# A change to a kernel

A Trainium2 kernel in Tile for eight cores. Each change is traced through the code before it is run; then its result is given, and at the end why.

## The inputs

From the reference program:

~~~python
kernel_name = 'mk_adaln_d1_jaxref_r4_08ee38'
~~~

The reference program's inputs, by name, type and shape, before any split over the cores:

~~~text
L0_attn_x: bfloat16 [4, 1024, 256]
L0_attn_wq: bfloat16 [256, 256]
L0_attn_bq: bfloat16 [256]
L0_attn_wk: bfloat16 [256, 256]
L0_attn_bk: bfloat16 [256]
L0_attn_wv: bfloat16 [256, 256]
L0_attn_bv: bfloat16 [256]
L0_attn_wg: bfloat16 [256, 256]
L0_attn_bg: bfloat16 [256]
L0_attn_wo: bfloat16 [256, 256]
L0_attn_bo: bfloat16 [256]
L0_attn_wd: bfloat16 [16, 256]
L0_attn_bd: bfloat16 [16]
L0_attn_gamma: bfloat16 [256]
L0_attn_beta: bfloat16 [256]
L0_ffn_norm_weight: bfloat16 [256]
L0_ffn_router_w: bfloat16 [8, 256]
L0_ffn_sw1: bfloat16 [256, 1024]
L0_ffn_sb1: bfloat16 [1024]
L0_ffn_sw2: bfloat16 [1024, 256]
L0_ffn_sb2: bfloat16 [256]
L0_ffn_ew1: bfloat16 [8, 256, 1024]
L0_ffn_eb1: bfloat16 [8, 1024]
L0_ffn_ew2: bfloat16 [8, 1024, 256]
L0_ffn_eb2: bfloat16 [8, 256]
L0_c: bfloat16 [4, 256]
L0_wmod: bfloat16 [256, 1536]
~~~

## The kernel

This version passes the check below. Parts that the changes do not touch are left out, as marked.

~~~python
import math
from contextlib import ExitStack
import ml_dtypes
import numpy as np
import concourse.bass as bass
import concourse.tile as tile
from concourse import mybir
from concourse.replica_groups import get_cc_xor_peer_info
from concourse.kernels.custom_comms.mesh import tile_mesh_allgather_device
F32 = mybir.dt.float32
BF = mybir.dt.bfloat16
I32 = mybir.dt.int32
U32 = mybir.dt.uint32
ACTF = mybir.ActivationFunctionType
ALU = mybir.AluOpType
AX = mybir.AxisListType
GROUPS = [list(range(8))]
# ... lines 18 to 21 left out
def input_shard_spec():
# ... lines 23 to 25 left out
    for n in ("bq", "bk", "bv", "bg", "bd", "gamma", "beta"):
        d["L0_attn_" + n] = ("hbm",)
    return d
def _tables():
    p = np.arange(128)
    pad = np.zeros((128, 2, 2, 4, 32), np.float32)
    blk = np.zeros((128, 4), np.float32)
    for g in range(2):
        for j in range(4):
            for d in range(16):
                f = 16 * (4 * g + j)
                pad[f + d, g, 0, j, d] = 1.0
                if d % 2 == 0:
                    pad[f + d + 1, g, 1, j, d] = -1.0
                else:
                    pad[f + d - 1, g, 1, j, d] = 1.0
    kone = np.zeros((128, 1), np.float32)
    cos = np.zeros((4, 32, 1024))
    sin = np.zeros((4, 32, 1024))
    inv = 1.0 / 10000.0 ** (np.arange(0, 16, 2) / 16.0)
    ang = np.arange(1024)[None, :] * np.concatenate([inv, inv])[:, None]
    cos[:, 0:16] = np.cos(ang)
    sin[:, 0:16] = np.sin(ang)
    cos[:, 16:18] = 1.0
    losel = np.zeros((128, 1), np.float32)
    for j in range(4):
# ... lines 52 to 58 stand in the diff
        [dlt, (128.0 - p)[:, None], kone, np.tile(np.arange(8.0), (128, 1)), dpos4, np.ones((128, 128)) / 16384.0], 1
    ).astype(np.float32)
    krow = (np.arange(1024)[None, :] - p[:, None]).astype(np.float32)
    return rope, small, f32t, krow
def kernel(tc, ins, outs):
    nc = tc.nc
    g_ = lambda n: ins["L0_" + n]
    out = outs[0]
    V, A, G, T = nc.vector, nc.scalar, nc.gpsimd, nc.tensor
    rope_np, small_np, f32_np, krow_np = _tables()
    rope_d = nc.inline_tensor(rope_np, name="tab_rope")
    small_d = nc.inline_tensor(small_np, name="tab_small")
    f32_d = nc.inline_tensor(f32_np, name="tab_f32")
    krow_d = nc.inline_tensor(krow_np, name="tab_krow")
    with (
        tc.tile_pool(name="const", bufs=1) as cp,
        tc.tile_pool(name="wts", bufs=1) as wp,
        tc.tile_pool(name="work", bufs=2) as sp,
        tc.tile_pool(name="psS", bufs=2, space=bass.MemoryType.PSUM) as psS,
        tc.tile_pool(name="psO", bufs=2, space=bass.MemoryType.PSUM) as psO,
        tc.tile_pool(name="psG", bufs=2, space=bass.MemoryType.PSUM) as psG,
        ExitStack() as stack,
    ):
        def gen(name, dtype=F32):
            return psG.tile([128, 512 if dtype == F32 else 1024], dtype, name=name, tag="gen")
        def big(name, dtype=F32):
            return psS.tile([128, 1024 if dtype == F32 else 2048], dtype, name=name, tag="S")
        pid = nc.sync.partition_id()
        par = pid & 1
        attn_scope = tc.tile_pool(name="attn", bufs=1)
        ap = attn_scope.__enter__()
        setup = tc.tile_pool(name="setup", bufs=1)
# ... lines 91 to 93 left out
        small = cp.tile([128, small_np.shape[1]], BF, name="small")
        f32t = cp.tile([128, f32_np.shape[1]], F32, name="f32t")
# ... lines 96 to 104 left out
        gbr = ap.tile([128, 2, 128], BF, name="gbr")
        def bcast(ap1d, n):
            return ap1d.unsqueeze(0).to_broadcast([n, ap1d.shape[0]])
        xflat = xf[:, :, :].rearrange("b t e -> (b t) e")
        A.preload_act_table_set("natural_log_exp_and_others")
        for i in range(4):
            nc.sync.dma_start(out=xt[:, 2 * i:2 * i + 2, :], in_=xflat[256 * i:256 * i + 256, :].rearrange("(t p) e -> p t e", p=128))
        A.dma_start(out=cT[:], in_=g_("c")[:, :].rearrange("o (k p) -> p (o k)", p=128))
        A.dma_start(out=wl[0][:], in_=g_("attn_wq")[:, :])
        A.dma_start(out=small[:], in_=small_d[:, :])
        A.dma_start(out=wl[1][:], in_=g_("attn_wk")[:, :])
        nc.sync.dma_start(out=wmodA[:], in_=g_("wmod")[:, 0:512].rearrange("(k p) n -> p k n", p=128))
        for i, n in enumerate(("bq", "bk")):
            nc.sync.dma_start(out=bqk[:, i:i + 1], in_=g_("attn_" + n)[:].unsqueeze(1))
# ... lines 119 to 127 left out
        nc.sync.dma_start(out=gbr[:, 0, :], in_=bcast(g_("attn_gamma")[:], 128))
        nc.sync.dma_start(out=gbr[:, 1, :], in_=bcast(g_("attn_beta")[:], 128))
        xo = cp.tile([128, 4, 256], BF, name="xo")
        nc.sync.dma_start(out=xo[:], in_=xflat[bass.ds(par * 512, 512), :].rearrange("(t p) e -> p t e", p=128))
        wol = cp.tile([128, 2, 2, 128], BF, name="wol")
        wo_v = g_("attn_wo")[:, :].rearrange("(t p) e -> p t e", p=128)
        for gg in range(2):
            off = par * 128 if gg == 0 else (1 - par) * 128
            nc.sync.dma_start(out=wol[:, :, gg, :], in_=wo_v[:, :, bass.ds(off, 128)])
        rwl = cp.tile([8, 256], BF, name="rwl")
        nc.sync.dma_start(out=rwl[:], in_=g_("ffn_router_w")[:, :])
        b1l = cp.tile([72, 128], BF, name="b1l")
        nc.sync.dma_start(out=b1l[0:64, :], in_=g_("ffn_eb1")[:, :].rearrange("e (j p) -> (e j) p", p=128))
        nc.sync.dma_start(out=b1l[64:72, :], in_=g_("ffn_sb1")[:].rearrange("(j p) -> j p", p=128))
        b2l = cp.tile([9, 256], BF, name="b2l")
        nc.sync.dma_start(out=b2l[0:8, :], in_=g_("ffn_eb2")[:, :])
        nc.sync.dma_start(out=b2l[8:9, :], in_=g_("ffn_sb2")[:].unsqueeze(0))
        nw = cp.tile([128, 256], BF, name="nw")
        nc.sync.dma_start(out=nw[:], in_=bcast(g_("ffn_norm_weight")[:], 128))
        bo = cp.tile([128, 256], BF, name="bo")
        nc.sync.dma_start(out=bo[:], in_=bcast(g_("attn_bo")[:], 128))
        w1 = wp.tile([128, 9, 2, 1024], BF, name="w1")
        w2 = wp.tile([128, 9, 8, 256], BF, name="w2")
        for e in [8] + list(range(8)):
            s1 = g_("ffn_sw1")[:, :] if e == 8 else g_("ffn_ew1")[e, :, :]
            s2 = g_("ffn_sw2")[:, :] if e == 8 else g_("ffn_ew2")[e, :, :]
            nc.sync.dma_start(out=w1[:, e, :, :], in_=s1.rearrange("(k p) n -> p k n", p=128))
            nc.sync.dma_start(out=w2[:, e, :, :], in_=s2.rearrange("(k p) n -> p k n", p=128))
        ident = small[:, 0:128]
# ... lines 157 to 162 stand in the diff
        iota8 = f32t[:, 9:17]
        dpos4 = f32t[:, 17:145]
        onesN = f32t[:, 145:273]
        cst = cp.tile([128, 8], F32, name="cst")
        for j, v in enumerate((1e-5, 1e-8, -5.0 * math.log(2.0), 1e-30, 1.0)):
            V.memset(cst[:, j:j + 1], v)
        EPS5, EPS8, B5LN2, TINY, ONE = (cst[:, j:j + 1] for j in range(5))
        kTm = [[ap.tile([128, 1024], BF, name=f"kTm{g}{j}") for j in range(4)] for g in range(2)]
        qaug = [ap.tile([128, 8, 4, 32], BF, name=f"qaug{g}") for g in range(2)]
        v1 = ap.tile([128, 8, 8, 17], BF, name="v1")
        for j in range(4):
            V.memset(kTm[0][j][:], 0.0)
        V.memset(qaug[0][:], 0.0)
        G.memset(v1[:, :, :, 16:17], 1.0)
        for j in range(4):
            G.memset(kTm[1][j][:], 0.0)
        G.memset(qaug[1][:], 0.0)
        def rsqrt_act(dst, src, eps, n, scale=1.0, tag="rs"):
            t = sp.tile([128, n], F32, name=tag, tag=tag)
            A.activation(t[:], src, ACTF.Ln, bias=eps, scale=scale)
            A.activation(dst, t[:], ACTF.Exp, scale=-0.5)
        def sigmoid_act(dst, src, n, tag):
            t = sp.tile([128, n], F32, name=tag, tag=tag)
            V.tensor_scalar(t[:], src, -1.0, 40.0, ALU.mult, ALU.min)
            A.activation(t[:], t[:], ACTF.Exp)
            A.activation(t[:], t[:], ACTF.Ln, bias=ONE)
            A.activation(dst, t[:], ACTF.Exp, scale=-1.0)
        WT = [ap.tile([128, 2, 512], BF, name=f"WT{i}") for i in range(2)]
        def make_WT(i):
            for k in range(2):
                pw = gen("pw")
                T.matmul(pw[:], wl[i][:, 128 * k:128 * k + 128], pad, start=True, stop=True)
                A.activation(WT[i][:, k, :], pw[:], ACTF.Copy)
# ... lines 196 to 201 left out
        sigmoid_act(sg[:], cT[:], 2, "sgc")
        def stats(hf):
            for t in range(4 * hf, 4 * hf + 4):
                V.bn_stats(stt[:, t, :], xt[:, t, :])
            for t in range(4 * hf, 4 * hf + 4):
                V.bn_aggr(mv[:, t, :], stt[:, t, :])
        def stats_r(hf):
            rsqrt_act(rstd[:, 4 * hf:4 * hf + 4], mv[:, 4 * hf:4 * hf + 4, 1], EPS5, 4, tag="rs1")
# ... lines 210 to 214 left out
        V.tensor_copy(scB[:], scT[:].unsqueeze(2).to_broadcast([128, 2, 128]))
# ... lines 216 to 218 left out
        pm = gen("pm")
        for ch in range(4):
            for k in range(2):
                T.matmul(pm[:, ch:ch + 1], wmodA[:, k, 128 * ch:128 * ch + 128], scT[:, k:k + 1], start=(ch == 0 and k == 0), stop=(k == 1), skip_group_check=True)
        for i in range(4):
            T.matmul(pm[:, 8 + 2 * i:10 + 2 * i], pad[:, 128 * i:128 * i + 128], bqk[:], start=False, stop=True, skip_group_check=True)
        sac = cp.tile([128, 4], F32, name="sac")
        V.tensor_copy(sac[:, 0:2], pm[:, 0:2])
        V.tensor_scalar(sac[:, 2:4], pm[:, 2:4], 1.0, None, ALU.add)
        bcol = cp.tile([128, 4, 2], F32, name="bcol")
        V.tensor_copy(bcol[:].rearrange("p a b -> p (a b)"), pm[:, 8:16])
        for g in range(2):
            V.tensor_tensor(bcol[:, 2 * g, 1:2], bcol[:, 2 * g, 1:2], kone, ALU.add)
        pv = gen("pv", BF)
        for k in range(2):
            for i in range(2):
                T.transpose(pv[:, 256 * k + 128 * i:256 * k + 128 * i + 128], wl[2 + i][:, 128 * k:128 * k + 128], ident)
            T.transpose(pv[:, 512 + 8 * k:520 + 8 * k], wdl[:, 128 * k:128 * k + 128], ident[0:8, 0:8])
# ... lines 237 to 241 left out
        for hf in range(2):
            for t in range(4 * hf, 4 * hf + 4):
                V.tensor_scalar(xh[:, t, :], xt[:, t, :], mv[:, t, 0:1], rstd[:, t:t + 1], ALU.subtract, ALU.mult)
            for k in range(2):
                px = gen("px", BF)
                for t in range(4):
                    T.transpose(px[:, 128 * t:128 * t + 128], xh[:, 4 * hf + t, 128 * k:128 * k + 128], ident)
                dst = hT[:, k, 512 * hf:512 * hf + 512]
                if k == 0:
                    A.activation(dst, px[:, 0:512], ACTF.Identity, scale=sac[:, 2 + k:3 + k], bias=sac[:, k:k + 1])
                else:
                    V.tensor_scalar(dst, px[:, 0:512], sac[:, 2 + k:3 + k], sac[:, k:k + 1], ALU.mult, ALU.add)
# ... lines 254 to 257 left out
        def proj_half(g, i, hf, fast):
            sl = slice(512 * hf, 512 * hf + 512)
            pp = big("pp") if fast else None
            pps = [pp[:, 0:512], pp[:, 512:1024]] if fast else [gen("pp0")[:], gen("pp1")[:]]
# ... lines 262 to 265 left out
            t2 = sp.tile([128, 512], BF, name="t2", tag="t2")
# ... lines 267 to 276 left out
            else:
# ... lines 278 to 282 left out
                src = t0 if fast else t1
# ... lines 284 to 288 left out
        def q_norm(g):
# ... lines 290 to 301 left out
            pr = sp.tile([128, 8, 4], F32, name="pr", tag="pr")
# ... lines 303 to 315 left out
        for k in range(2):
            for t in range(8):
                T.matmul(phx[:, k:k + 1], xh[:, t, 128 * k:128 * k + 128], ones_bf[:, 0:1], start=(t == 0 and k == 0), stop=(t == 7), skip_group_check=True)
# ... lines 319 to 321 left out
        V.tensor_tensor(hm[:], hm[:], sac[:, 0:2], ALU.add)
        V.tensor_copy(hmb[:], hm[:].unsqueeze(2).to_broadcast([128, 2, 128]))
        for hf in range(2):
            proj_half(0, 0, hf, True)
        pz = gen("pz")
        for k in range(2):
            T.matmul(pz[:, 0:8], hmb[:, k, :], wdT[:, k, :], start=(k == 0), stop=(k == 1))
        z = up.tile([128, 8], F32, name="z")
        V.tensor_tensor(z[:], pz[:, 0:8], bdr[:], ALU.add)
        pd = up.tile([128, 8], F32, name="pd")
        sigmoid_act(pd[:], z[:], 8, "sgz")
        A.activation(pd[:], pd[:], ACTF.Exp, scale=-8.0 * math.log(2.0), bias=B5LN2)
        ld = ap.tile([128, 8], F32, name="ld")
        A.activation(ld[:], pd[:], ACTF.Ln, scale=-1.0, bias=ONE)
        for hf in range(2):
            proj_half(0, 1, hf, True)
        Dh = ap.tile([128, 8, 128], BF, name="Dh")
        for h in range(8):
            (V if h == 0 else G).tensor_scalar(Dh[:, h, :], dpos4, ld[:, h:h + 1], None, ALU.mult)
        def v_half(hf):
            pvv = gen("pvv")
            for t4 in range(4):
                for k in range(2):
                    T.matmul(pvv[:, 128 * t4:128 * t4 + 128], hT[:, k, 512 * hf + 128 * t4:512 * hf + 128 * t4 + 128], WvgT[:, k, 0:128], start=(k == 0), stop=(k == 1), skip_group_check=True)
            V.tensor_tensor(
                v1[:, 4 * hf:4 * hf + 4, :, 0:16],
                pvv[:].rearrange("p (t h c) -> p t h c", t=4, c=16),
                brow[:, 0, :].rearrange("p (h c) -> p h c", c=16).unsqueeze(1).to_broadcast([128, 4, 8, 16]),
                ALU.add,
# ... lines 351 to 354 left out
        V.tensor_tensor(facl[:, 0:7, :], ld[:].unsqueeze(1).to_broadcast([128, 7, 8]), dlt.unsqueeze(2).to_broadcast([128, 7, 8]), ALU.mult)
        V.tensor_scalar(facl[:, 7, :], ld[:], d128, None, ALU.mult)
        fac = ap.tile([128, 8, 8], F32, name="fac")
        A.activation(fac[:], facl[:], ACTF.Exp)
        Dq = fac[:, 7, :]
        for hf in range(2):
# ... lines 361 to 365 left out
        def v_decay(g, d):
            n = 7 - d
            V.tensor_tensor(
                Vd[:, dbase[d]:dbase[d] + n, 4 * g:4 * g + 4, :],
                v1[:, d + 1:8, 4 * g:4 * g + 4, :],
                fac[:, d, 4 * g:4 * g + 4].unsqueeze(2).unsqueeze(1).to_broadcast([128, n, 4, 17]),
# ... lines 372 to 375 left out
        bc = cp.tile([128, 1024], F32, name="bc")
        gabo = cp.tile([128, 256], F32, name="gabo")
        def mod_rows(ch):
            pr = gen("pmr")
            for k in range(2):
                T.matmul(pr[:], scB[:, k, :], wmodB[:, k, 512 * ch:512 * ch + 512], start=(k == 0), stop=(k == 1))
            V.tensor_copy(bc[:, 512 * ch:512 * ch + 512], pr[:])
        def mod_floor():
            G.tensor_scalar(bc[:, 512:768], bc[:, 512:768], 1.0, None, ALU.add)
            for c0 in (0, 768):
                sgn = sp.tile([128, 256], F32, name="sgn", tag="sgn", bufs=1)
                v = bc[:, c0:c0 + 256]
                G.tensor_scalar(sgn[:], v, 0.0, 2.0, ALU.is_ge, ALU.mult)
                G.tensor_scalar(sgn[:], sgn[:], -1.0, None, ALU.add)
                G.tensor_tensor(v, v, sgn[:], ALU.mult)
                G.tensor_scalar(v, v, 0.25, None, ALU.max)
                G.tensor_tensor(v, v, sgn[:], ALU.mult)
            G.tensor_tensor(gabo[:], bc[:, 0:256], bo[:], ALU.mult)
        mod_rows(0)
        mod_rows(1)
        setup.__exit__(None, None, None)
        ptp = stack.enter_context(tc.tile_pool(name="pt", bufs=4, reuse_waits="tile"))
        krow = ptp.tile([128, 1024], F32, name="krow", bufs=1)
        nc.sync.dma_start(out=krow[:], in_=krow_d[:, :])
        gt = ap.tile([128, 8, 128], BF, name="gt")
        gz = ap.tile([128, 8, 128], BF, name="gz")
        ge = ap.tile([128, 8, 128], F32, name="ge")
        def g_half(hf):
            pg = gen("pgt")
            for t4 in range(4):
                for k in range(2):
                    T.matmul(pg[:, 128 * t4:128 * t4 + 128], hT[:, k, 512 * hf + 128 * t4:512 * hf + 128 * t4 + 128], WvgT[:, k, 128:256], start=(k == 0), stop=(k == 1), skip_group_check=True)
            V.tensor_tensor(gz[:, 4 * hf:4 * hf + 4, :], pg[:].rearrange("p (t c) -> p t c", t=4), brow[:, 1, :].unsqueeze(1).to_broadcast([128, 4, 128]), ALU.add)
            e = ge[:, 4 * hf:4 * hf + 4, :]
            V.tensor_scalar(e, gz[:, 4 * hf:4 * hf + 4, :], -1.0, 40.0, ALU.mult, ALU.min)
        def g_exp():
            A.activation(ge[:], ge[:], ACTF.Exp)
        def g_add():
# ... lines 414 to 421 stand in the diff
        xb = cp.tile([128, 4, 256], F32, name="xb")
        def consts_a():
            pwo = gen("pwo", BF)
            for gg in range(2):
                for mo in range(2):
                    T.transpose(pwo[:, 256 * gg + 128 * mo:256 * gg + 128 * mo + 128], wol[:, mo, gg, :], ident)
                T.transpose(pwo[:, 512 + 8 * gg:520 + 8 * gg], rwl[:, 128 * gg:128 * gg + 128], ident[0:8, 0:8])
            for gg in range(2):
                V.tensor_tensor(woT[:, gg, :], pwo[:, 256 * gg:256 * gg + 256], bc[:, 0:256], ALU.mult)
            V.tensor_copy(rwT[:].rearrange("p k n -> p (k n)"), pwo[:, 512:528])
        def consts_b():
            pb1 = gen("pb1", BF)
            T.transpose(pb1[:, 0:72], b1l[:], ident[0:72, 0:72])
            V.tensor_copy(b1c[:], pb1[:, 0:72])
            for t in range(4):
                G.tensor_tensor(xb[:, t, :], xo[:, t, :], gabo[:], ALU.add)
        pay = ap.tile([128, 8, 128], BF, name="pay")
        rcv = cp.tile([128, 2, 4, 128], BF, name="rcv")
        lG = ap.tile([128, 8, 8], F32, name="lG")
        def scores(h, kt):
            g, j = h // 4, h % 4
            ps = big("ps")
            for hf in range(2):
                diag = kt // 4 == hf
                T.matmul(ps[:, 512 * hf:512 * hf + 512], kTm[g][j][:, 128 * kt:128 * kt + 128], QTa[g][:, 512 * hf:512 * hf + 512], start=True, stop=not diag, skip_group_check=True)
                if diag:
                    T.matmul(ps[:, 128 * kt:128 * kt + 128], ident, Dh[:, h, :], start=False, stop=True, skip_group_check=True)
            return ps
        def expo(ps):
            P = ptp.tile([128, 1024], BF, name="P", tag="P")
            A.activation(P[:], ps[:], ACTF.Exp, scale=0.25)
            return P
        def new_og(slow):
            return (psG if slow else psO).tile([128, 2, 8, 17], F32, name="og", tag="gen" if slow else "og")
        def weigh(h, kt, P, og):
            for qt in range(8):
                if qt >= kt:
                    rhs, f = v1[:, kt, h, :], 0
                else:
                    rhs, f = Vd[:, dbase[kt - qt - 1] + qt, h, :], 1
                T.matmul(og[:, f, qt, :], P[:, 128 * qt:128 * qt + 128], rhs, start=(kt == 0 and qt == 0), stop=(kt == 7), skip_group_check=True)
        def attn_slow(h):
            og = new_og(True)
# ... lines 465 to 505 stand in the diff
            for qt in range(8):
                ps = big("ps")
                for hf in range(2):
                    T.matmul(ps[:, 512 * hf:512 * hf + 512], QTa[g][:, 128 * qt:128 * qt + 128], kTm[g][j][:, 512 * hf:512 * hf + 512], start=True, stop=True)
                sc = sp.tile([128, 1024], F32, name="scs", tag="scs", bufs=1)
                V.tensor_scalar(sc[:], krow[:], -128.0 * qt, 0.0, ALU.add, ALU.max)
                V.scalar_tensor_tensor(sc[:], sc[:], ld4[:, h:h + 1], ps[:], ALU.mult, ALU.add)
                V.tensor_reduce(dmx[:, qt:qt + 1], sc[:], AX.X, ALU.max)
            V.tensor_tensor(nm[g][:, :, j], nm[g][:, :, j], dmx[:], ALU.subtract)
        def guard():
            lf = lG[:].rearrange("p j t -> p (j t)")
            ok = sp.tile([128, 64], F32, name="ok", tag="ok", bufs=1)
            okc = sp.tile([128, 1], F32, name="okc", tag="okc", bufs=1)
            V.tensor_scalar(ok[:], lf, L_MIN, None, ALU.is_ge)
            V.scalar_tensor_tensor(ok[:], lf, L_MAX, ok[:], ALU.is_le, ALU.mult, accum_out=okc[:])
            badb = sp.tile([128, 1], BF, name="badb", tag="badb", bufs=1)
            V.tensor_scalar(badb[:], okc[:], -1.0, 64.0, ALU.mult, ALU.add)
            pf = gen("pf")
            T.matmul(pf[0:1, 0:1], badb[:], ones_bf[:, 0:1], start=True, stop=True)
            fl = sp.tile([1, 1], I32, name="fl", tag="fl")
            V.tensor_copy(fl[:], pf[0:1, 0:1])
            return fl
        def redo(fl):
            fv = nc.values_load(fl[0:1, 0:1], min_val=0, max_val=8192)
            with tc.If(fv > 0):
                for h in range(8):
                    true_max(h)
# ... lines 533 to 540 stand in the diff
                for arm in tc.SwitchCoreId([mybir.EngineType.Pool], n=128):
                    p = arm.logical % 2
                    peer = get_cc_xor_peer_info(arm.logical, 1, node_id_4=arm.node_id_4)
# ... lines 544 to 551 stand in the diff
        bg = [idle, mod_floor, pj(1, 0), idle, vd[0], pj(1, 1), idle, vd[1], idle, pj(0, 0), vd[2], vd[3], idle, pj(0, 1), vd[4], vd[5], lambda: q_norm(1), vd[6], lambda: q_shift(1)]
# ... lines 553 to 562 stand in the diff
                ps = scores(*its[n + 1])
# ... lines 564 to 668 stand in the diff
                    jj = q * 4 + j4
# ... lines 670 to 713 stand in the diff
~~~

## The check

Each version is built for the chip and then run in the instruction-level simulator with its race detector on. The run must end, and the outputs must be finite and agree with the reference within bounds. A version can fail by a data race, a semaphore race, a deadlock, NaN or inf, wrong values, a read of memory that it has not written, or a refusal by the build. The simulator fills memory that was never written with NaN and refuses most reads of bytes that still belong to an earlier tile. Tile gives a tile its slot at its first write; tiles of one tag take their slots in the order in which the code first writes them, while other ready work may be reordered; a deadlock over slots is found when the kernel is built.

## Change 1, to the kernel above

~~~diff
--- before.py
+++ after.py
@@ -52,7 +52,7 @@
         blk[32 * j:32 * j + 16, j] = 1.0
         kone[32 * j + 16:32 * j + 18] = 1.0
     rope = np.concatenate([cos.reshape(128, 1024), sin.reshape(128, 1024)], 1).astype(ml_dtypes.bfloat16)
-    small = np.concatenate([np.eye(128), np.ones((128, 128)), pad.reshape(128, -1), blk], 1).astype(ml_dtypes.bfloat16)
+    small = np.concatenate([np.eye(128), np.ones((128, 128)), pad.reshape(128, -1), blk, np.tile(np.arange(64.0), (128, 8)), (p[:, None] < p[None, :])], 1).astype(ml_dtypes.bfloat16)
     dlt = (p[:, None] + 128 * np.arange(7)[None, :]).astype(np.float32)
     dpos4 = 4.0 * np.maximum(p[:, None] - p[None, :], 0)
     f32t = np.concatenate(
@@ -157,6 +157,8 @@
         ones_bf = small[:, 128:256]
         pad = small[:, 256:768]
         blk = small[:, 768:772]
+        iota64 = small[:, 772:1284].rearrange("p (e c) -> p e c", c=64)
+        tri = small[:, 1284:1412]
         dlt = f32t[:, 0:7]
         d128 = f32t[:, 7:8]
         kone = f32t[:, 8:9]
@@ -414,8 +416,12 @@
             V.tensor_scalar(ge[:], ge[:], 1.0, None, ALU.add)
         def g_rec(t):
             V.reciprocal(ge[:, t, :], ge[:, t, :])
+        gb = ap.tile([128, 8, 128], BF, name="gb")
         def g_mul():
-            G.tensor_tensor(gt[:], gz[:], ge[:], ALU.mult)
+            G.tensor_tensor(gz[:], gz[:], ge[:], ALU.mult)
+        def g_mul2():
+            G.tensor_tensor(gt[:], gz[:], gbr[:, 0, :].unsqueeze(1).to_broadcast([128, 8, 128]), ALU.mult)
+            G.tensor_tensor(gb[:], gz[:], gbr[:, 1, :].unsqueeze(1).to_broadcast([128, 8, 128]), ALU.mult)
         woT = cp.tile([128, 2, 256], BF, name="woT")
         rwT = cp.tile([128, 2, 8], BF, name="rwT")
         b1c = cp.tile([128, 72], F32, name="b1c")
@@ -465,41 +471,32 @@
             for kt in range(8):
                 weigh(h, kt, expo(scores(h, kt)), og)
             return og
-        def finish_head(h, og, slow=False):
-            g, j = h // 4, h % 4
+        def finish_a(h, og):
             o = sp.tile([128, 8, 17], F32, name="o", tag="o")
             V.tensor_copy(o[:], og[:, 0, :, :])
             V.scalar_tensor_tensor(o[:, 0:7, :], og[:, 1, 0:7, :], Dq[:, h:h + 1], o[:, 0:7, :], ALU.mult, ALU.add)
             V.tensor_scalar(lG[:, h, :], o[:, :, 16], 1e-36, None, ALU.max)
             rl = sp.tile([128, 8], F32, name="rl", tag="rl")
             V.reciprocal(rl[:], lG[:, h, :])
-            on = sp.tile([128, 8, 16], F32, name="on", tag="on")
+            on = sp.tile([128, 8, 16], F32, name="on", tag="on", bufs=6)
             sq = sp.tile([128, 8, 16], F32, name="sq", tag="sq")
             s2 = sp.tile([128, 2], F32, name="s2", tag="s2")
-            V.tensor_tensor(on[:], o[:, :, 0:16], rl[:].unsqueeze(2).to_broadcast([128, 8, 16]), ALU.mult)
-            V.tensor_reduce(s2[:, 0:1], on[:], AX.XY, ALU.add)
-            onf = on[:].rearrange("p t c -> p (t c)")
-            V.scalar_tensor_tensor(sq[:].rearrange("p t c -> p (t c)"), onf, 1.0, onf, ALU.mult, ALU.mult, accum_out=s2[:, 1:2])
+            V.scalar_tensor_tensor(on[:], o[:, :, 0:16], 1.0, rl[:].unsqueeze(2).to_broadcast([128, 8, 16]), ALU.mult, ALU.mult, accum_out=s2[:, 0:1])
+            V.scalar_tensor_tensor(sq[:], on[:], 1.0, on[:], ALU.mult, ALU.mult, accum_out=s2[:, 1:2])
             pg = gen("pg")
             T.matmul(pg[:, 0:2], onesN, s2[:], start=True, stop=True)
-            mg = sp.tile([128, 2], F32, name="mg", tag="mg")
+            mg = sp.tile([128, 2], F32, name="mg", tag="mg", bufs=6)
             V.tensor_copy(mg[:], pg[:, 0:2])
-            vr = sp.tile([128, 1], F32, name="vr", tag="vr")
-            V.tensor_tensor(vr[:], mg[:, 0:1], mg[:, 0:1], ALU.mult)
-            V.tensor_tensor(vr[:], mg[:, 1:2], vr[:], ALU.subtract)
-            V.tensor_scalar(vr[:], vr[:], 0.0, None, ALU.max)
-            yield
+            vr = sp.tile([128, 1], F32, name="vr", tag="vr", bufs=6)
+            V.scalar_tensor_tensor(vr[:], mg[:, 0:1], mg[:, 0:1], mg[:, 1:2], ALU.mult, ALU.subtract)
+            V.tensor_scalar(vr[:], vr[:], 0.0, -1.0, ALU.min, ALU.mult)
+            return on, mg, vr
+        def finish_b(h, on, mg, vr):
+            c0 = 16 * h
             rg = sp.tile([128, 1], F32, name="rg", tag="rg")
             rsqrt_act(rg[:], vr[:], EPS5, 1, tag="rs2")
-            ag = sp.tile([128, 16], F32, name="ag", tag="ag")
-            c0 = 16 * h
-            V.tensor_scalar(ag[:], gbr[:, 0, c0:c0 + 16], rg[:, 0:1], None, ALU.mult)
-            V.scalar_tensor_tensor(on[:], on[:], mg[:, 0:1], ag[:].unsqueeze(1).to_broadcast([128, 8, 16]), ALU.subtract, ALU.mult)
-            V.tensor_tensor(on[:], on[:], gbr[:, 1, c0:c0 + 16].unsqueeze(1).to_broadcast([128, 8, 16]), ALU.add)
-            if h < 5 and not slow:
-                V.tensor_copy(pay[:, :, c0:c0 + 16], on[:])
-            else:
-                V.tensor_tensor(pay[:, :, c0:c0 + 16], on[:], gt[:, :, c0:c0 + 16], ALU.mult)
+            V.scalar_tensor_tensor(on[:], on[:], mg[:, 0:1], gt[:, :, c0:c0 + 16], ALU.subtract, ALU.mult)
+            V.scalar_tensor_tensor(pay[:, :, c0:c0 + 16], on[:], rg[:, 0:1], gb[:, :, c0:c0 + 16], ALU.mult, ALU.add)
         def true_max(h):
             g, j = h // 4, h % 4
             dmx = sp.tile([128, 8], F32, name="dmx", tag="dmx", bufs=1)
@@ -533,8 +530,7 @@
                 for g in range(2):
                     q_shift(g)
                 for h in range(8):
-                    for _ in finish_head(h, attn_slow(h), True):
-                        pass
+                    finish_b(h, *finish_a(h, attn_slow(h)))
         def exchange():
             with tc.collective(replica_groups=GROUPS, shared_outs=[rcv[:]], sems=1, alternate_barrier_sems=True) as cc:
                 (recv,) = cc.sems
@@ -544,8 +540,6 @@
                     cc.remote_dma(rcv[:, 1], pay[:, 4 - 4 * p:8 - 4 * p, :], remote_sem=recv, pid=peer.peer_pid, routing_id=peer.peer_routing_id, dma_engine_mask=peer.peer_dma_mask)
                     cc.remote_dma(rcv[:, 0], pay[:, 4 * p:4 * p + 4, :], remote_sem=recv, pid=arm.pa.pnc, routing_id=arm.pa.rid, dma_engine_mask=peer.peer_dma_mask)
                 cc.wait_inc(recv, 32, acquire=[rcv[:]])
-        def gate_early():
-            G.tensor_tensor(pay[:, :, 0:80], pay[:, :, 0:80], gt[:, :, 0:80], ALU.mult)
         vd = [lambda d=d: v_decay(1, d) for d in range(7)]
         pj = lambda i, hf: (lambda: proj_half(1, i, hf, False))
         idle = lambda: None
@@ -553,10 +547,11 @@
         bg += [lambda: g_half(0), idle, lambda: g_half(1), g_exp, g_add]
         for t in range(8):
             bg += [lambda t=t: g_rec(t)]
-        bg += [consts_a, g_mul, consts_b]
+        bg += [g_mul, consts_a, g_mul2, consts_b]
         its = [(h, kt) for h in range(8) for kt in range(8)]
         ps = scores(*its[0])
         og, fin = None, None
+        late = []
         for n, (h, kt) in enumerate(its):
             P = expo(ps)
             if n + 1 < len(its):
@@ -564,105 +559,163 @@
             if kt == 0:
                 og = new_og(False)
             weigh(h, kt, P, og)
-            if kt in (1, 4) and fin is not None:
-                if next(fin, 1) == 1:
-                    fin = None
+            if kt == 1 and fin is not None:
+                late.append((fin[0], *finish_a(*fin)))
             elif bg:
                 bg.pop(0)()
-            if (h, kt) == (6, 0):
-                gate_early()
+            elif late and kt != 0:
+                finish_b(*late.pop(0))
             if kt == 7:
-                fin = finish_head(h, og)
-        next(fin)
+                fin = (h, og)
+        while late:
+            finish_b(*late.pop(0))
+        r = finish_a(*fin)
         fl = guard()
-        next(fin, None)
+        finish_b(fin[0], *r)
         redo(fl)
         exchange()
         stack.close()
         attn_scope.__exit__(None, None, None)
         fp = stack.enter_context(tc.tile_pool(name="ffn", bufs=2, reuse_waits="tile"))
-        ffn_tiles = {}
-        def post_tile(t):
+        x2 = fp.tile([128, 4, 256], F32, name="x2", bufs=1)
+        comb = cp.tile([128, 4, 9], F32, name="comb")
+        over = cp.tile([128, 4, 8], F32, name="over")
+        V.memset(comb[:, :, 8:9], 1.0)
+        gbB = bc[:, 768:1024]
+        HC = [dict(), dict()]
+        def og1(name, dtype=F32):
+            return psO.tile([128, 512 if dtype == F32 else 1024], dtype, name=name, tag="og")
+        def pre_a(c):
             pt = gen("pt", BF)
-            aT = fp.tile([128, 2, 128], BF, name="aT", tag="aT")
-            for gg in range(2):
-                T.transpose(pt[:, 128 * gg:128 * gg + 128], rcv[:, gg, t, :], ident)
-            V.tensor_copy(aT[:].rearrange("p k n -> p (k n)"), pt[:, 0:256])
-            po = gen("po")
-            for gg in range(2):
-                T.matmul(po[:, 0:256], aT[:, gg, :], woT[:, gg, :], start=(gg == 0), stop=(gg == 1))
-            x2 = cp.tile([128, 256], F32, name=f"x2{t}")
-            V.tensor_tensor(x2[:], po[:, 0:256], xb[:, t, :], ALU.add)
-            s6 = sp.tile([128, 6], F32, name="s6", tag="s6")
-            mv2 = sp.tile([128, 2], F32, name="mv2", tag="mv2")
-            V.bn_stats(s6[:], x2[:])
-            V.bn_aggr(mv2[:], s6[:])
-            r2 = sp.tile([128, 1], F32, name="r2", tag="r2")
-            rsqrt_act(r2[:], mv2[:, 1:2], EPS5, 1, tag="rs3")
-            h2 = fp.tile([128, 256], F32, name="h2", tag="h2")
-            V.scalar_tensor_tensor(h2[:], x2[:], mv2[:, 0:1], bc[:, 512:768], ALU.subtract, ALU.mult)
-            V.scalar_tensor_tensor(h2[:], h2[:], r2[:, 0:1], bc[:, 256:512], ALU.mult, ALU.add)
+            aT = fp.tile([128, 2, 2, 128], BF, name="aT", tag="aT")
+            for tt in range(2):
+                for gg in range(2):
+                    T.transpose(pt[:, 256 * tt + 128 * gg:256 * tt + 128 * gg + 128], rcv[:, gg, 2 * c + tt, :], ident)
+            A.activation(aT[:].rearrange("p t k n -> p (t k n)"), pt[:, 0:512], ACTF.Copy)
+            po = og1("po")
+            for tt in range(2):
+                for gg in range(2):
+                    T.matmul(po[:, 256 * tt:256 * tt + 256], aT[:, tt, gg, :], woT[:, gg, :], start=(gg == 0), stop=(gg == 1), skip_group_check=True)
+            V.tensor_tensor(x2[:, 2 * c:2 * c + 2, :], po[:].rearrange("p (t n) -> p t n", t=2), xb[:, 2 * c:2 * c + 2, :], ALU.add)
+        def pre_b(c):
+            D = HC[c]
+            mv2 = sp.tile([128, 2, 2], F32, name="mv2", tag="mv2")
+            for tt in range(2):
+                s6 = sp.tile([128, 6], F32, name="s6", tag="s6")
+                V.bn_stats(s6[:], x2[:, 2 * c + tt, :])
+                V.bn_aggr(mv2[:, tt, :], s6[:])
+            r2 = sp.tile([128, 2], F32, name="r2", tag="r2")
+            rsqrt_act(r2[:], mv2[:, :, 1], EPS5, 2, tag="rs3")
+            h2 = fp.tile([128, 2, 256], F32, name="h2", tag="h2")
             hs = fp.tile([128, 256], F32, name="hs", tag="hs")
-            ss = sp.tile([128, 1], F32, name="ss", tag="ss")
-            A.activation(hs[:], h2[:], ACTF.Square, accum_out=ss[:])
-            r3 = sp.tile([128, 1], F32, name="r3", tag="r3")
-            rsqrt_act(r3[:], ss[:], EPS8, 1, scale=1.0 / 256.0, tag="rs4")
-            nb = fp.tile([128, 256], BF, name="nb", tag="nb")
-            V.scalar_tensor_tensor(nb[:], h2[:], r3[:, 0:1], nw[:], ALU.mult, ALU.mult)
-            return x2, nb
-        nTs, combs, cbTs = [], [], []
-        x2s = []
-        def pre_half(hf):
-            nT = cp.tile([128, 2, 256], BF, name=f"nT{hf}")
+            ss = sp.tile([128, 2], F32, name="ss", tag="ss")
+            for tt in range(2):
+                V.scalar_tensor_tensor(h2[:, tt, :], x2[:, 2 * c + tt, :], mv2[:, tt, 0:1], bc[:, 512:768], ALU.subtract, ALU.mult)
+            for tt in range(2):
+                V.scalar_tensor_tensor(h2[:, tt, :], h2[:, tt, :], r2[:, tt:tt + 1], bc[:, 256:512], ALU.mult, ALU.add)
+                A.activation(hs[:], h2[:, tt, :], ACTF.Square, accum_out=ss[:, tt:tt + 1])
+            r3 = sp.tile([128, 2], F32, name="r3", tag="r3")
+            rsqrt_act(r3[:], ss[:], EPS8, 2, scale=1.0 / 256.0, tag="rs4")
+            nb = fp.tile([128, 2, 256], BF, name="nb", tag="nb")
             pn = gen("pn", BF)
             for tt in range(2):
-                x2, nb = post_tile(2 * hf + tt)
-                x2s.append(x2)
+                V.scalar_tensor_tensor(nb[:, tt, :], h2[:, tt, :], r3[:, tt:tt + 1], nw[:], ALU.mult, ALU.mult)
                 for k in range(2):
-                    T.transpose(pn[:, 256 * k + 128 * tt:256 * k + 128 * tt + 128], nb[:, 128 * k:128 * k + 128], ident)
-            V.tensor_copy(nT[:].rearrange("p k n -> p (k n)"), pn[:, 0:512])
-            nTs.append(nT)
-            return nT
-        def route(hf):
-            nT = nTs[hf]
-            comb = cp.tile([128, 2, 9], F32, name=f"comb{hf}")
-            cbT = cp.tile([9, 256], BF, name=f"cbT{hf}")
+                    T.transpose(pn[:, 256 * k + 128 * tt:256 * k + 128 * tt + 128], nb[:, tt, 128 * k:128 * k + 128], ident)
+            nT = fp.tile([128, 2, 256], BF, name="nT", tag="nT")
+            A.activation(nT[:].rearrange("p k n -> p (k n)"), pn[:, 0:512], ACTF.Copy)
+            D["nb"], D["nT"] = nb, nT
+        def route(c):
+            D = HC[c]
+            nT = D["nT"]
+            t2 = slice(2 * c, 2 * c + 2)
             pl = gen("pl")
             for tt in range(2):
                 for k in range(2):
                     T.matmul(pl[:, 8 * tt:8 * tt + 8], nT[:, k, 128 * tt:128 * tt + 128], rwT[:, k, :], start=(tt == 0 and k == 0), stop=(k == 1), skip_group_check=True)
-            pr = sp.tile([128, 16], F32, name="prb", tag="prb")
-            sigmoid_act(pr[:], pl[:, 0:16], 16, "sgr")
-            V.memset(comb[:, :, 8:9], 1.0)
-            for tt in range(2):
-                p8 = pr[:, 8 * tt:8 * tt + 8]
-                v8 = sp.tile([128, 8], F32, name="v8", tag="v8")
-                V.max(v8[:], p8)
-                ix = sp.tile([128, 8], U32, name="ix", tag="ix")
-                V.max_index(ix[:], v8[:], p8)
-                ixf = sp.tile([128, 2], F32, name="ixf", tag="ixf")
-                V.tensor_copy(ixf[:], ix[:, 0:2])
-                den = sp.tile([128, 1], F32, name="den", tag="den")
-                V.scalar_tensor_tensor(den[:], v8[:, 0:1], 1e-6, v8[:, 1:2], ALU.add, ALU.add)
-                V.reciprocal(den[:], den[:])
-                w12 = sp.tile([128, 2], F32, name="w12", tag="w12")
-                V.tensor_scalar(w12[:], v8[:, 0:2], den[:, 0:1], None, ALU.mult)
-                m1 = sp.tile([128, 8], F32, name="m1", tag="m1")
-                V.tensor_scalar(m1[:], iota8, ixf[:, 0:1], w12[:, 0:1], ALU.is_equal, ALU.mult)
-                V.tensor_scalar(comb[:, tt, 0:8], iota8, ixf[:, 1:2], w12[:, 1:2], ALU.is_equal, ALU.mult)
-                V.tensor_tensor(comb[:, tt, 0:8], comb[:, tt, 0:8], m1[:], ALU.add)
+            pr = sp.tile([128, 2, 8], F32, name="prb", tag="prb")
+            sigmoid_act(pr[:].rearrange("p t e -> p (t e)"), pl[:, 0:16], 16, "sgr")
+            v8 = sp.tile([128, 2, 8], F32, name="v8", tag="v8")
+            ix = sp.tile([128, 2, 8], U32, name="ix", tag="ix")
+            for tt in range(2):
+                V.max(v8[:, tt, :], pr[:, tt, :])
+            for tt in range(2):
+                V.max_index(ix[:, tt, :], v8[:, tt, :], pr[:, tt, :])
+            ixf = sp.tile([128, 2, 2], F32, name="ixf", tag="ixf")
+            V.tensor_copy(ixf[:], ix[:, :, 0:2])
+            io = iota8.unsqueeze(1).to_broadcast([128, 2, 8])
+            eq = sp.tile([128, 2, 2, 8], F32, name="eq", tag="eq")
+            for s in range(2):
+                V.tensor_tensor(eq[:, s], io, ixf[:, :, s:s + 1].to_broadcast([128, 2, 8]), ALU.is_equal)
+            sel = sp.tile([128, 2, 8], BF, name="sel", tag="sel")
+            V.tensor_tensor(sel[:], eq[:, 0], eq[:, 1], ALU.add)
+            pp = gen("pos")
+            for tt in range(2):
+                T.matmul(pp[:, 8 * tt:8 * tt + 8], tri, sel[:, tt, :], start=(tt == 0), stop=True, skip_group_check=True)
+            den = sp.tile([128, 2, 1], F32, name="den", tag="den")
+            V.scalar_tensor_tensor(den[:], v8[:, :, 0:1], 1e-6, v8[:, :, 1:2], ALU.add, ALU.add)
+            V.reciprocal(den[:], den[:])
+            w12 = sp.tile([128, 2, 2], F32, name="w12", tag="w12")
+            V.tensor_tensor(w12[:], v8[:, :, 0:2], den[:].to_broadcast([128, 2, 2]), ALU.mult)
+            posm = sp.tile([128, 2, 8], F32, name="posm", tag="posm")
+            V.scalar_tensor_tensor(posm[:], pp[:, 0:16].rearrange("p (t e) -> p t e", e=8), 1.0, sel[:], ALU.add, ALU.mult)
+            V.tensor_scalar(posm[:], posm[:], -1.0, None, ALU.add)
+            S = fp.tile([128, 2, 8, 64], BF, name="S", tag="S")
+            for tt in range(2):
+                V.tensor_tensor(S[:, tt], iota64, posm[:, tt, :].unsqueeze(2).to_broadcast([128, 8, 64]), ALU.is_equal)
+            for s in range(2):
+                V.tensor_tensor(eq[:, s], eq[:, s], w12[:, :, s:s + 1].to_broadcast([128, 2, 8]), ALU.mult)
+            V.tensor_tensor(comb[:, t2, 0:8], eq[:, 0], eq[:, 1], ALU.add)
+            V.scalar_tensor_tensor(over[:, t2, :], posm[:], 63.5, comb[:, t2, 0:8], ALU.is_ge, ALU.mult)
+            Sw = fp.tile([128, 2, 8, 64], BF, name="Sw", tag="Sw")
+            for tt in range(2):
+                G.tensor_tensor(Sw[:, tt], S[:, tt], comb[:, 2 * c + tt, 0:8].unsqueeze(2).to_broadcast([128, 8, 64]), ALU.mult)
             combb = sp.tile([128, 2, 9], BF, name="combb", tag="combb")
-            V.tensor_copy(combb[:], comb[:])
+            V.tensor_copy(combb[:], comb[:, t2, :])
             pct = gen("pct", BF)
             for tt in range(2):
                 T.transpose(pct[0:9, 128 * tt:128 * tt + 128], combb[:, tt, :], ident)
+            cbT = fp.tile([9, 256], BF, name="cbT", tag="cbT")
             V.tensor_copy(cbT[:], pct[0:9, 0:256])
-            combs.append(comb)
-            cbTs.append(cbT)
-        accs = {}
-        def expert(hf, e):
-            nT, comb = nTs[hf], combs[hf]
-            hh = fp.tile([128, 8, 256], BF, name="hh", tag="hh", bufs=2)
+            D["S"], D["Sw"], D["cbT"] = S, Sw, cbT
+        def gather(c):
+            D = HC[c]
+            xg = fp.tile([128, 2, 8, 128], BF, name="xg", tag="xg")
+            for tt in range(2):
+                pg = big("pgx")
+                for k in range(2):
+                    T.matmul(pg[:, 512 * k:512 * k + 512], D["nb"][:, tt, 128 * k:128 * k + 128], D["S"][:, tt].rearrange("p e c -> p (e c)"), start=True, stop=True)
+                for k in range(2):
+                    src = pg[:, 512 * k:512 * k + 512].rearrange("p (e c) -> p e c", c=64)
+                    dst = xg[:, k, :, 64 * tt:64 * tt + 64]
+                    if k == 0:
+                        A.activation(dst, src, ACTF.Copy)
+                    else:
+                        V.tensor_copy(dst, src)
+            D["xg"] = xg
+        def scatter_mats(c):
+            D = HC[c]
+            pc = og1("pc", BF)
+            for e in range(8):
+                for tt in range(2):
+                    T.transpose(pc[64 * tt:64 * tt + 64, 128 * e:128 * e + 128], D["Sw"][:, tt, e, :], ident)
+            CT = fp.tile([128, 8, 128], BF, name="CT", tag="CT")
+            for q in range(2):
+                eng_dst, eng_src = CT[:, 4 * q:4 * q + 4, :], pc[:, 512 * q:512 * q + 512].rearrange("p (e n) -> p e n", e=4)
+                if q == 0:
+                    A.activation(eng_dst, eng_src, ACTF.Copy)
+                else:
+                    V.tensor_copy(eng_dst, eng_src)
+            D["CT"] = CT
+        def relu(dst, src, e, jj, on_act):
+            b = b1c[:, 8 * e + jj:8 * e + jj + 1]
+            if on_act:
+                A.activation(dst, src, ACTF.Relu, bias=b)
+            else:
+                V.tensor_scalar(dst, src, b, 0.0, ALU.add, ALU.max)
+        def hidden(e, c):
+            nT = HC[c]["nT"]
+            hh = fp.tile([128, 8, 256], BF, name="hh", tag="hh", bufs=1)
             for q in range(2):
                 ph = big("ph")
                 for j4 in range(4):
@@ -670,44 +723,102 @@
                     for k in range(2):
                         T.matmul(ph[:, 256 * j4:256 * j4 + 256], w1[:, e, k, 128 * jj:128 * jj + 128], nT[:, k, :], start=(k == 0), stop=(k == 1), skip_group_check=True)
                 for j4 in range(4):
-                    jj = q * 4 + j4
-                    src, dst, b = ph[:, 256 * j4:256 * j4 + 256], hh[:, jj, :], b1c[:, 8 * e + jj:8 * e + jj + 1]
-                    if j4 < 2:
-                        A.activation(dst, src, ACTF.Relu, bias=b)
-                    else:
-                        V.tensor_scalar(dst, src, b, 0.0, ALU.add, ALU.max)
-            for tt in range(2):
-                py = psO.tile([128, 256], F32, name="py", tag="og")
+                    relu(hh[:, q * 4 + j4, :], ph[:, 256 * j4:256 * j4 + 256], e, q * 4 + j4, j4 < 2)
+            return hh
+        def shared(c):
+            D = HC[c]
+            hh = hidden(8, c)
+            acc = gen("acc")
+            for tt in range(2):
                 for jj in range(8):
-                    T.matmul(py[:], hh[:, jj, 128 * tt:128 * tt + 128], w2[:, e, jj, :], start=(jj == 0), stop=(jj == 7 and e != 8))
-                if e == 8:
-                    T.matmul(py[:], cbTs[hf][:, 128 * tt:128 * tt + 128], b2l[:], start=False, stop=True)
-                    acc = fp.tile([128, 256], F32, name="acc", tag="acc", bufs=4)
-                    accs[hf, tt] = acc
-                    V.tensor_copy(acc[:], py[:])
-                else:
-                    acc = accs[hf, tt]
-                    V.scalar_tensor_tensor(acc[:], py[:], comb[:, tt, e:e + 1], acc[:], ALU.mult, ALU.add)
+                    T.matmul(acc[:, 256 * tt:256 * tt + 256], hh[:, jj, 128 * tt:128 * tt + 128], w2[:, 8, jj, :], start=(tt == 0 and jj == 0), stop=False, skip_group_check=True)
+            D["acc"] = acc
+            D["y"] = fp.tile([128, 8, 256], BF, name="y", tag="y")
+        def expert(c, e):
+            D = HC[c]
+            hg = fp.tile([128, 8, 128], BF, name="hg", tag="hg")
+            ph = big("phg")
+            for jj in range(8):
+                for k in range(2):
+                    T.matmul(ph[:, 128 * jj:128 * jj + 128], w1[:, e, k, 128 * jj:128 * jj + 128], D["xg"][:, k, e, :], start=(k == 0), stop=(k == 1), skip_group_check=True)
+            for jj in range(8):
+                relu(hg[:, jj, :], ph[:, 128 * jj:128 * jj + 128], e, jj, jj % 2 == 0)
+            py = og1("py")
+            for jj in range(8):
+                T.matmul(py[:, 0:256], hg[:, jj, :], w2[:, e, jj, :], start=(jj == 0), stop=(jj == 7))
+            if e % 2 == 0:
+                A.activation(D["y"][:, e, :], py[:, 0:256], ACTF.Copy)
+            else:
+                V.tensor_copy(D["y"][:, e, :], py[:, 0:256])
+        def combine(c):
+            D = HC[c]
+            acc = D["acc"]
+            for tt in range(2):
+                T.matmul(acc[:, 256 * tt:256 * tt + 256], D["cbT"][:, 128 * tt:128 * tt + 128], b2l[:], start=False, stop=False, skip_group_check=True)
+            for e in range(8):
+                for tt in range(2):
+                    r = slice(64 * tt, 64 * tt + 64)
+                    T.matmul(acc[:, 256 * tt:256 * tt + 256], D["CT"][r, e, :], D["y"][r, e, :], start=False, stop=(e == 7), skip_group_check=True)
+        def overflow_flag():
+            ov = sp.tile([128, 1], F32, name="ov", tag="ov")
+            ob2 = sp.tile([128, 32], F32, name="ob2", tag="ob2")
+            V.tensor_scalar(ob2[:], over[:].rearrange("p t e -> p (t e)"), 0.0, None, ALU.is_gt)
+            V.tensor_reduce(ov[:], ob2[:], AX.X, ALU.add)
+            ovb = sp.tile([128, 1], BF, name="ovb", tag="ovb")
+            V.tensor_copy(ovb[:], ov[:])
+            pf = gen("pf2")
+            T.matmul(pf[0:1, 0:1], ovb[:], ones_bf[:, 0:1], start=True, stop=True)
+            f2 = sp.tile([1, 1], I32, name="f2", tag="f2")
+            V.tensor_copy(f2[:], pf[0:1, 0:1])
+            return f2
+        def overflow(f2):
+            fv2 = nc.values_load(f2[0:1, 0:1], min_val=0, max_val=4096)
+            with tc.If(fv2 > 0):
+                for c in range(2):
+                    for e in range(8):
+                        hh = hidden(e, c)
+                        for tt in range(2):
+                            py = og1("pyo")
+                            for jj in range(8):
+                                T.matmul(py[:, 0:256], hh[:, jj, 128 * tt:128 * tt + 128], w2[:, e, jj, :], start=(jj == 0), stop=(jj == 7))
+                            tmp = fp.tile([128, 256], F32, name="hs", tag="hs")
+                            V.scalar_tensor_tensor(tmp[:], py[:, 0:256], over[:, 2 * c + tt, e:e + 1], gbB, ALU.mult, ALU.mult)
+                            V.tensor_tensor(x2[:, 2 * c + tt, :], x2[:, 2 * c + tt, :], tmp[:], ALU.add)
         out_v = out[:, :, :].rearrange("b n f -> (b n) f").rearrange("(r h t p) f -> h p r t f", r=8, h=2, p=128)
-        def finish_half(hf):
+        def finish_half(c):
+            acc = HC[c]["acc"]
+            t2 = slice(2 * c, 2 * c + 2)
+            fo = fp.tile([128, 2, 256], F32, name="fo", tag="fo", bufs=1)
             ob = fp.tile([128, 2, 256], BF, name="ob", tag="ob")
-            for tt in range(2):
-                acc = accs[hf, tt]
-                V.tensor_tensor(acc[:], acc[:], bc[:, 768:1024], ALU.mult)
-                V.tensor_tensor(ob[:, tt, :], acc[:], x2s[2 * hf + tt][:], ALU.add)
-            ev = fp.tile([128, 8, 2, 256], BF, name=f"ev", tag="ev", bufs=2)
+            V.tensor_tensor(fo[:], acc[:].rearrange("p (t n) -> p t n", t=2), gbB.unsqueeze(1).to_broadcast([128, 2, 256]), ALU.mult)
+            V.tensor_tensor(ob[:], fo[:], x2[:, t2, :], ALU.add)
+            ev = fp.tile([128, 8, 2, 256], BF, name="ev", tag="ev", bufs=2)
             tile_mesh_allgather_device(tc, ev[:].rearrange("p r t f -> p r (t f)"), ob[:].rearrange("p t f -> p (t f)"), "R p f -> S p R f", replica_groups=GROUPS)
             for r in range(8):
-                nc.sync.dma_start(out=out_v[hf, :, r], in_=ev[:, r])
-        pre_half(0)
+                nc.sync.dma_start(out=out_v[c, :, r], in_=ev[:, r])
+        pre_a(0)
+        pre_a(1)
+        pre_b(0)
+        shared(0)
         route(0)
-        expert(0, 8)
-        pre_half(1)
+        gather(0)
+        expert(0, 0)
+        pre_b(1)
+        expert(0, 1)
+        scatter_mats(0)
+        expert(0, 2)
+        route(1)
+        f2 = overflow_flag()
+        for e in range(3, 8):
+            expert(0, e)
+        gather(1)
+        combine(0)
+        overflow(f2)
+        finish_half(0)
+        shared(1)
         for e in range(8):
-            expert(0, e)
+            expert(1, e)
             if e == 0:
-                route(1)
-        finish_half(0)
-        for e in [8] + list(range(8)):
-            expert(1, e)
+                scatter_mats(1)
+        combine(1)
         finish_half(1)
~~~

### Trace

1. Hunks in diff order.
- `small` gains 512 columns of `iota64` and 128 of `tri`.
- `gb` (2 KiB per partition) is added, and `g_mul` splits into `g_mul` and `g_mul2`.
- `finish_head` becomes `finish_a` and `finish_b`; `on`, `mg` and `vr` get `bufs=6`.
- `gate_early` goes, and the head loop keeps a `late` list.
- The FFN becomes token gather per expert: `S`, `Sw`, `xg`, `CT`, `y`, `x2`, `over`, with PSUM tags `gen` (2), `S` (2) and `og` (2).
- `acc` moves from SBUF to a `gen` PSUM bank. `combine` and `overflow` are new.

2. Constants: 128+128+512+4 = 772, so `iota64` is 772:1284 and `tri` 1284:1412. The tile takes its width from `small_np.shape[1]`. The `small_d` transfer covers every column, so both slices are written before use.

3. Normalisation: `vr` = mean·mean − E[x²] = −var, then `ALU.min` 0 and times −1 gives max(var, 0). `finish_b` computes (on−mean)·gt·rg+gb, where gt = gate·gamma and gb = gate·beta. That equals the old gated result. Its multiplies stay finite.

4. Does `finish_b` ever precede `g_mul2`? `bg` has 19+5+8+4 = 36 entries. Trips n=0..8 pop nine, n=9 goes to `finish_a`, and 17, 25 and 33 are skipped likewise. The 36th pop falls at n=39. At n=40, kt is 0, so nothing is popped. n=41 adds head 4, and n=42 runs the first `finish_b`. Program order puts both products before it, so Tile sees the dependence.

5. Could six slots of `on` be exceeded? Before n=42 the heads held are 0 to 4, which is five. From n=42 to 47 six trips drain the list, and later heads add one each. Five of six slots is the peak. The attention `og` of head h is read at kt=1 of head h+1, while only two `og` tiles exist; the third is first written later, so no slot cycle forms.

6. Routing: `tri[p,m]` is 1 for p<m, so `pp` holds the count of earlier selected tokens. `posm` = (pos+1)·sel−1 is −1 for unselected tokens and the slot for others. Token with pos 0 gives 0 and matches `iota64` column 0; pos 63 matches 63; pos 64 matches nothing and `over` takes its weight. `cbT` still carries the full weight for the bias `b2l`, and `overflow` adds only `w2` products times `gbB`. The sums agree.

7. Gather shapes: lhsT `nb[:, tt, 128k:...]` [128,128], rhs `S[:, tt]` [128,512], each k in its own bank of a two-bank `big`. `xg[:, k, e, 64*tt:...]` is filled for both tt. In `expert`, `py` rows 0–63 are tt=0 slots and 64–127 are tt=1 slots. Unused slots give relu(b1) products, finite, and their `CT` entries are zero.

8. Does holding `acc` starve `gen`? `acc` lives from `shared(0)` to `finish_half(0)`. In that window `pl`, `pos`, `pct`, `pn`, `pl`, `pos`, `pct`, `pf2` use the other slot one after another; each is evacuated without needing the next (`sigmoid_act` reads `pl`, `posm` reads `pos`, `cbT` reads `pct`). The second `acc` is written after `finish_half(0)`. No circular wait appears.

9. Accumulation bits of `acc`: `start=(tt == 0 and jj == 0)` clears the whole bank; columns 256:512 then find clear bits and overwrite. Later matmuls use `start=False` and add. The numeric plan is right as long as the writes land.

10. `scatter_mats`: a transpose of `Sw[:, tt, e, :]` reads all 128 partitions and writes `pc[64*tt:64*tt+64, ...]`. The two halves are different column tiles on disjoint partitions of one bank. The Trainium skill's PSUM page allows column tiles to do that at the same time.

11. `combine` is different: `T.matmul(acc[:, 256 * tt:256 * tt + 256], D["CT"][r, e, :], D["y"][r, e, :], ...)` with `r = slice(64 * tt, 64 * tt + 64)`. For e=0, tt=0 the contraction is over partitions 0–63, so the row tile starts at 0 and writes fp32 columns 0–255 on all 128 partitions. For tt=1 the contraction is over 64–127, a row tile starting at 64, writing columns 256–511. `acc` is [128,512] F32, 2 KiB, so one bank, and both outputs cover all four quadrants.

12. Do the disjoint columns save it? The Trainium skill's PSUM page says different row tiles may not access one bank at the same time, that software must synchronise them, and that two TensorE writes from different row tiles of one tiling mode into one bank × quadrant raise the collision at four or more columns; here it is 256.

13. Does anything order the pair? Both sit on TensorE's queue with nothing between them. The TensorE page gives start and end in program order for matmuls, yet it also describes different row tiles running concurrently with starts about 4 ns apart. So queue order does not separate a 256-column stream from the next. Tile gives two TensorE instructions queue order only, and its bank protection excludes exactly this case. The e loop alternates 0, 64, 0, 64 sixteen times for each c, so overlap is certain rather than occasional. The other K=9 matmul from `cbT` starts at row 0 and adds no second position.

14. Remaining places: `overflow` uses `og` and `S` tags and full-K matmuls; `finish_half` reads `acc` on VectorE after the last write, which Tile waits for. The `V.scalar_tensor_tensor` on `pp` has one PSUM input. `x2` and `over` are fully written before `overflow`. The attention-phase space total cannot be formed, since several `ap` and setup tiles are left out.

15. Weighing: routing, slots and flags hold. The one fault found is in `combine(0)`: alternating row tiles 0 and 64 write one PSUM bank with no order but the queue. The forecast is a PSUM bank conflict, reported as a race at `combine(0)`, before any wrong output is compared. The remaining doubt is whether the check models concurrent row tiles.

Verdict before the run: it fails with a data race (chance of passing: 27 in 100).

### Result

The version failed with a data race.

~~~text
concourse.bass_interp.WorkerRaceCondition: Worker process crashed during simulation: 1 (exit code 1), 2 (exit code 1), 3 (exit code 1), 4 (exit code 1), 7 (exit code 1), 8 (exit code 1)
Worker 1 raised bass_rust.PsumBankConflict: PSUM bank conflict (core 0): PE WRITE(acc_3771) and the earlier PE WRITE(acc_3771) both use PSUM bank 7, partitions 0-31, and nothing orders them: the earlier instruction is PE instruction #2104 and engine PE is only synchronized with PE instructions through #2060. PSUM collision: two Tensor Engine matmuls from different row tiles (stationary operands at SBUF partitions 0 and 64, tiling mode 64x128) write the same PSUM bank quadrant (partitions 0-127 and 0-127) without ordering. The PE array runs different row tiles of one tiling mode concurrently; o [cut]
Prior Instruction I-4269 :  PE Matmult out=[dt.float32@acc_3771_set:[[512, 128], [1, 256]]] in=[dt.bfloat16@y_3788_set:[[2048, 64], [1, 256]], dt.bfloat16@CT_3975_set:[[1024, 64], [1, 128]]] start_tensor_calc=False stop_tensor_calc=False tile_size=(64, 128) tile_position=(0, 0) ldweights=False  layer=timed_kernel
Current Instruction I-4270 :  PE Matmult out=[dt.float32@acc_3771_set+256:[[512, 128], [1, 256]]] in=[dt.bfloat16@y_3788_set+131072:[[2048, 64], [1, 256]], dt.bfloat16@CT_3975_set+65536:[[1024, 64], [1, 128]]] start_tensor_calc=False stop_tensor_calc=False tile_size=(64, 128) tile_position=(64, 0) ldweights=False  layer=timed_kernel
Prior Instruction Traceback:
File "kernel.py", line 815, in kernel
combine(0)
File "kernel.py", line 761, in combine
T.matmul(acc[:, 256 * tt:256 * tt + 256], D["CT"][r, e, :], D["y"][r, e, :], start=False, stop=(e == 7), skip_group_check=True)
~~~

## Trying a fix

Steps 11 to 13 found it: I-4269 contracts partitions 0-63, I-4270 partitions 64-127 (mode 64x128), both writing acc_3771 in bank 7 unordered. The message is cut. A repair needs one row tile: full contractions over a `CT` zeroed in the other token tile's half.

~~~diff
--- before.py
+++ after.py
@@ -700,8 +700,11 @@
                 for tt in range(2):
                     T.transpose(pc[64 * tt:64 * tt + 64, 128 * e:128 * e + 128], D["Sw"][:, tt, e, :], ident)
-            CT = fp.tile([128, 8, 128], BF, name="CT", tag="CT")
-            for q in range(2):
-                eng_dst, eng_src = CT[:, 4 * q:4 * q + 4, :], pc[:, 512 * q:512 * q + 512].rearrange("p (e n) -> p e n", e=4)
-                if q == 0:
+            CT = fp.tile([128, 2, 8, 128], BF, name="CT", tag="CT", bufs=1)
+            V.memset(CT[64:128, 0, :, :], 0.0)
+            V.memset(CT[0:64, 1, :, :], 0.0)
+            for tt in range(2):
+                r = slice(64 * tt, 64 * tt + 64)
+                eng_dst, eng_src = CT[r, tt, :, :], pc[r, :].rearrange("p (e n) -> p e n", e=8)
+                if tt == 0:
                     A.activation(eng_dst, eng_src, ACTF.Copy)
                 else:
@@ -758,6 +761,5 @@
             for e in range(8):
                 for tt in range(2):
-                    r = slice(64 * tt, 64 * tt + 64)
-                    T.matmul(acc[:, 256 * tt:256 * tt + 256], D["CT"][r, e, :], D["y"][r, e, :], start=False, stop=(e == 7), skip_group_check=True)
+                    T.matmul(acc[:, 256 * tt:256 * tt + 256], D["CT"][:, tt, e, :], D["y"][:, e, :], start=False, stop=(e == 7), skip_group_check=True)
         def overflow_flag():
             ov = sp.tile([128, 1], F32, name="ov", tag="ov")
~~~

Every expert matmul in `combine` now contracts 128 partitions from row 0, so no second row tile exists. The other half adds zero times finite `y`. `CT` doubles to 4 KiB but has one slot instead of two, so space is unchanged; `scatter_mats(1)` follows `combine(0)`, so its slot comes free. The transposes of `scatter_mats(0)` precede the reported pair in code. The remaining risk is a hidden fault in overflow, the second half or the final numbers. Chance of passing: 80 in 100.

The patched version passed the check.

The run confirms that `combine` passes once every matmul there starts at row 0; nothing ran on a chip. The patch cures the fault and keeps the change's gather scheme. It gives up concurrent row tiles, multiplies `y` rows by zeros, and makes the second `CT` wait for `combine(0)`. The zeroed halves and `bufs=1` were not tested apart. The try's "A repair needs one row tile" is too strong: the rule would also be met by an order between the two row tiles' matmuls, which was not tried. The printed code shows no second place with this slip.

## Why change 1 failed

The deciding rule is in the message and on the Trainium skill's PSUM page: two row tiles of one tiling mode may not write one bank × quadrant unordered. Tile gives two TensorE instructions queue order only. Before the change each accumulation into `py` contracted all 128 partitions, or 9 from row 0, so one row position served the bank. A chip would be harmed: the page records error 1004 from four fp32 columns per matmul, and here there are 256.

The trace in hindsight. The forecast before the first run was right, and steps 11 to 13 decided it. Step 13's sixteen matmuls per `combine` call hold (8 × 2).

Step 4 stands: n=41 is head 5, kt=1, which adds head 4, and n=42 runs the first `finish_b`. Step 5's "From n=42 to 47 six trips drain the list" is wrong in its count: five entries are drained in five trips, n=42 to 46, and its peak of five stands.

Step 8's `gen` list is complete for its window: both `pt` tiles come before `acc`. The first result settles the doubt in step 15: the checker does model concurrent row tiles. The pass of the patched version shows that this was the one fault the check met.

To carry over. When a change contracts over partition slices that start at different rows, check that matmuls from different row tiles of one tiling mode do not write one PSUM bank × quadrant without an order between them; disjoint columns and queue order do not protect them.
